# Graph-network layers over edges sorted into blocks of 128 nodes

A Trainium2 kernel in raw Bass, and a series of changes to it. Each change is traced through the code, then its result is given.

The kernel sorts 400000 edges into records grouped by blocks of 128 nodes, then alternates edge passes with dense node steps. An edge pass runs over C = 404 chunks of G = 8 tiles: the sync queue loads records into a ring of four slots, and the vector engine builds one-hot matrices. The tensor engine multiplies those by per-edge values into the PSUM tensor `sums`, and the vector engine adds the sums into `acc` at the block numbers read from `blk`. In the tensor kinds the tensor and scalar engines also run a small network per edge through `front`, `hidden` and `weights`. Counting semaphores such as `weights_made`, `values_made`, `sums_made` and `added` order the engines, with each value computed from the chunk number.

## The inputs

The reference program's inputs, by name, type and shape:

~~~text
x: float32 [12500, 16]
src: int32 [400000]
dst: int32 [400000]
edge_attr_3: float32 [400000, 3]
edge_attr_48: float32 [400000, 48]
edge_attr_8: float32 [400000, 8]
L0_gnn_W1: float32 [64, 32]
L0_gnn_b1: float32 [64]
L0_gnn_W2: float32 [16, 64]
L0_gnn_b2: float32 [16]
L1_gnn_fc0_w1: float32 [48, 48]
L1_gnn_fc0_b1: float32 [48]
L1_gnn_fc0_w2: float32 [48, 320]
L1_gnn_fc0_b2: float32 [320]
L1_gnn_fc1_w1: float32 [48, 48]
L1_gnn_fc1_b1: float32 [48]
L1_gnn_fc1_w2: float32 [48, 320]
L1_gnn_fc1_b2: float32 [320]
L1_gnn_bn0_gs: float32 [16]
L1_gnn_bn0_bs: float32 [16]
L1_gnn_bn0_gv: float32 [4]
L1_gnn_bn1_gs: float32 [16]
L1_gnn_bn1_bs: float32 [16]
L2_gnn_edge_w: float32 [3, 8, 256]
L2_gnn_edge_b: float32 [3, 256]
L2_gnn_root_w: float32 [3, 16, 16]
L2_gnn_root_b: float32 [3, 16]
L2_gnn_bn_gamma: float32 [2, 16]
L2_gnn_bn_beta: float32 [2, 16]
L2_gnn_pred_w: float32 [16, 16]
L2_gnn_pred_b: float32 [16]
L3_gnn_W: float32 [16, 16]
L3_gnn_b: float32 [16]
~~~

## The kernel

This version passes the check below. Parts that the changes do not touch are left out, as marked.

~~~python
from contextlib import ExitStack, contextmanager
import concourse.bass as bass
from concourse import mybir
F32 = mybir.dt.float32
BF16 = mybir.dt.bfloat16
I32 = mybir.dt.int32
ALU = mybir.AluOpType
ACT = mybir.ActivationFunctionType
AX = mybir.AxisListType
P = 128
N = 12500
E = 400000
D = 16
NB = -(-N // P)
LAST = N - (NB - 1) * P
G = 8
RING = 4
C = -(-(E // P + NB) // (G * RING)) * RING
T = C * G
RD = 11
PARTS = 3
RS = 6 + 48 * PARTS // 2
EP = E // P
SG = 25
SC = EP // SG
EPS = 1e-5
TB = 32
def run_chunks(eng, total, ring, body):
    head = ring + total % ring
    for c in range(head):
        body(c, c % ring, c // ring)
    with eng.Fori(0, (total - head) // ring) as i:
        for h in range(head, head + ring):
            body(i * ring + h, h % ring, i + h // ring)
def wait_past(eng, sem, value):
    if not isinstance(value, int) or value > 0:
        eng.wait_ge(sem, value)
def block_numbers(eng, regs, blk, c):
    eng.load(regs, blk[0:1, bass.ds(c * G, G)])
    return [eng.snap(r, min_val=0, max_val=NB - 1) for r in regs]
def split_parts(nc, link, v, parts):
    link(nc.vector.tensor_copy(parts[0], v))
    link(nc.vector.tensor_sub(v, v, parts[0]))
    link(nc.vector.tensor_copy(parts[1], v))
    return nc.vector.tensor_sub(parts[2], v, parts[1])
class Chain:
    def __init__(self, eng, sem, per=0):
        self.eng, self.sem, self.per, self.base, self.n = eng, sem, per, 0, 0
    def turn(self, c):
        self.base, self.n = (c * self.per if self.per else 0), 0
    def link(self, ins):
        ins.then_inc(self.sem, 1)
        self.n += 1
        self.eng.wait_ge(self.sem, self.base + self.n)
    def end(self):
        assert not self.per or self.n == self.per, (self.n, self.per)
@contextmanager
def phase_semaphores(nc, tag):
    with ExitStack() as ctx:
        held = []
        def sem(name):
            held.append(ctx.enter_context(nc.semaphore(f"{tag}_{name}")))
            return held[-1]
        yield sem
        with nc.Block() as block:
            @block.sync
            def _(sp):
                for s in held:
                    sp.sem_clear(s)
def make_consts(nc, ctx):
    k = {}
    for name, shape, dt in (("ident", [P, P], F32), ("identb", [P, P], BF16), ("ones", [P, P], F32),
                            ("before", [P, P], F32), ("iota", [P, P], F32), ("tile_no", [P, TB], F32),
                            ("in_last", [P, 1], F32), ("part", [P, 1], F32)):
        k[name] = ctx.enter_context(nc.sbuf_tensor(name, shape, dt))
    s_fill = ctx.enter_context(nc.semaphore("s_const_fill"))
    with nc.Block() as block:
        @block.gpsimd
        def _(pool):
            nc.gpsimd.memset(k["ident"][:, :], 0.0).then_inc(s_fill, 1)
            nc.gpsimd.memset(k["identb"][:, :], 0.0).then_inc(s_fill, 1)
            nc.gpsimd.memset(k["ones"][:, :], 1.0).then_inc(s_fill, 1)
            nc.gpsimd.memset(k["before"][:, :], 1.0).then_inc(s_fill, 1)
            nc.gpsimd.iota(k["iota"][:, :], [[1, P]], base=0, channel_multiplier=0,
                           allow_small_or_imprecise_dtypes=True).then_inc(s_fill, 1)
            nc.gpsimd.iota(k["tile_no"][:, :], [[1, TB]], base=0, channel_multiplier=TB,
                           allow_small_or_imprecise_dtypes=True).then_inc(s_fill, 1)
            nc.gpsimd.iota(k["part"][:, :], [[1, 1]], base=0, channel_multiplier=1,
                           allow_small_or_imprecise_dtypes=True).then_inc(s_fill, 1)
            pool.wait_ge(s_fill, 7)
            nc.gpsimd.tensor_scalar(k["in_last"][:, :], k["part"][:, :], float(LAST), None, ALU.is_lt)\
# ... lines 92 to 101 left out
def sort_edges(nc, k, src, dst, ea3, ea48, ea8, rec_d, rec_s, blk_dram, blk, deg, rows_out):
# ... lines 103 to 108 left out
    with ExitStack() as ctx:
        sem = ctx.enter_context(phase_semaphores(nc, "sort"))
        def sb(name, shape, dt=F32):
            return ctx.enter_context(nc.sbuf_tensor(name, shape, dt))
# ... lines 113 to 116 left out
        with ExitStack() as ph:
            oh_hi = {q: ph.enter_context(nc.sbuf_tensor(f"oh_hi_{q}", [P, 2, 5, NB], BF16)) for q in keys}
            hist = {q: ph.enter_context(nc.psum_tensor(f"hist_{q}", [P, 512], F32)) for q in keys}
            part = ph.enter_context(nc.psum_tensor("part_base", [P, 2, 256], F32))
            scan = {n: ph.enter_context(nc.sbuf_tensor(f"scan_{n}", [P, NB], F32))
                    for n in ("h", "tiles", "end", "one")}
            tot = ph.enter_context(nc.sbuf_tensor("scan_tot", [P, NB], I32))
            tile_ge = ph.enter_context(nc.sbuf_tensor("tile_ge", [P, TB, NB], F32))
            tile_blk = ph.enter_context(nc.sbuf_tensor("tile_blk", [P, TB], F32))
            tile_blk_i = ph.enter_context(nc.sbuf_tensor("tile_blk_i", [P, 2, TB], I32))
            blank_d = ph.enter_context(nc.sbuf_tensor("blank_d", [P, G, RD], F32))
            blank_s = ph.enter_context(nc.sbuf_tensor("blank_s", [P, G, RS], F32))
# ... lines 129 to 132 left out
            HT = 5
            HC = EP // HT
            with nc.Block() as block:
                @block.sync
                def _(sp):
# ... lines 138 to 143 left out
                    sp.dma_start(rec_s.rearrange("(c p g) f -> p c (g f)", p=P, g=G),
                                 blank_s[:, :, :].rearrange("p g f -> p (g f)").unsqueeze(1)
                                 .to_broadcast([P, C, G * RS])).then_inc(blanks_out, 16)
                    for n, q in enumerate(keys):
                        sp.wait_ge(blk_ready, n + 1)
# ... lines 149 to 156 left out
                def _(pool):
                    nc.gpsimd.memset(blank_d[:, :, :], 0.0).then_inc(blanks_set, 1)
                    nc.gpsimd.memset(blank_s[:, :, :], 0.0).then_inc(blanks_set, 1)
                    pool.wait_ge(blanks_set, 2)
                    nc.gpsimd.memset(blank_d[:, :, 1:2], -1.0).then_inc(blanks_set, 1)
                    nc.gpsimd.memset(blank_s[:, :, 1:2], -1.0).then_inc(blanks_set, 1)
                @block.tensor
                def _(pe):
# ... lines 165 to 177 left out
                    for n, q in enumerate(keys):
# ... lines 179 to 181 left out
                        nc.tensor.matmul(part[:, 1, 0:NB], k["ones"][:, :], scan["h"][:, :],
                                         start=True, stop=True).then_inc(part_ready, 1)
                @block.vector
                def _(dve):
# ... lines 186 to 232 left out
        count = {q: ctx.enter_context(nc.psum_tensor(f"count_{q}", [P, 512], F32)) for q in keys}
# ... lines 234 to 247 left out
        def attr_part(slot, n):
            at = 48 * (1, 0, 2)[n]
            return out_s[:, slot, :, 6:RS].bitcast(BF16)[:, :, at:at + 48]
        with nc.Block() as block:
# ... lines 252 to 277 left out
            def _(act):
                def body(c, slot, turn):
                    act.wait_ge(sq_ready, c + 1)
                    nc.scalar.activation(nrm[:, :], nrm[:, :], ACT.Sqrt).then_inc(norm_ready, 1)
                run_chunks(act, SC, 2, body)
            @block.vector
            def _(dve):
                chain = Chain(dve, rank_chain, per=2 * SG * 2 + 29)
                link = chain.link
                def body(c, slot, turn):
# ... lines 288 to 305 left out
                    for t in range(SG):
                        for q in keys:
                            link(nc.vector.tensor_tensor_reduce(
                                junk[q][:, :], oh[q][:, t, :], place[q][:, :], 1.0, 0.0, ALU.mult,
                                ALU.add, pos[q][:, t:t + 1]))
                            link(nc.vector.tensor_add(place[q][:, :], place[q][:, :], oh[q][:, t, :]))
                    for q in keys:
# ... lines 313 to 321 left out
                        link(nc.vector.tensor_tensor(row[q][:, slot, :], low[q][:, :], pos_i[q][:, :],
                                                     ALU.bitwise_or))
                    link(nc.vector.tensor_copy(out_s[:, slot, :, 0:1].bitcast(I32),
                                               node["d"][:, bass.ds(c * SG, SG)].unsqueeze(2)))
                    link(nc.vector.tensor_copy(out_d[:, slot, :, 0:1].bitcast(I32),
                                               node["s"][:, bass.ds(c * SG, SG)].unsqueeze(2)))
                    link(nc.vector.tensor_scalar(out_s[:, slot, :, 1:2],
                                                 lo["s"][:, bass.ds(c * SG, SG)].unsqueeze(2), 1.0, None,
                                                 ALU.mult))
                    link(nc.vector.tensor_scalar(out_d[:, slot, :, 1:2],
                                                 lo["d"][:, bass.ds(c * SG, SG)].unsqueeze(2), 1.0, None,
                                                 ALU.mult))
                    link(nc.vector.tensor_copy(out_s[:, slot, :, 2:3].bitcast(I32),
                                               row["d"][:, slot, :].unsqueeze(2)))
                    link(nc.vector.memset(out_d[:, slot, :, 10:11], 1.0))
                    dve.wait_ge(norm_ready, c + 1)
                    link(nc.vector.tensor_scalar(nrm[:, :], nrm[:, :], 1e-12, None, ALU.add))
                    link(nc.vector.reciprocal(rcp[:, :], nrm[:, :]))
                    link(nc.vector.tensor_mul(vec[:, slot, :, :], vec[:, slot, :, :],
                                              rcp[:, :].unsqueeze(2).to_broadcast([P, SG, 3])))
                    link(nc.vector.tensor_scalar(out_s[:, slot, :, 3:6], vec[:, slot, :, :], 3.0 ** 0.5,
                                                 None, ALU.mult))
                    dve.sem_inc(rows_ready, 1)
                    chain.end()
                run_chunks(dve, SC, 2, body)
                dve.wait_ge(ohs_used, SC)
                for q in keys:
                    nc.vector.tensor_copy(deg[q][:, :], count[q][:, 0:NB])
            @block.gpsimd
            def _(pool):
                def body(c, slot, turn):
                    pool.wait_ge(rows_ready, c + 1)
                    pool.sem_inc(pool_turn, 1)
                    for t in range(SG):
                        nc.gpsimd.indirect_dma_start(
                            rec_s, bass.IndirectOffsetOnAxis(ap=row["s"][:, slot, t:t + 1], axis=0),
                            out_s[:, slot, t, :], None).then_inc(rows_out[slot], 16)
                        nc.gpsimd.indirect_dma_start(
                            rec_d, bass.IndirectOffsetOnAxis(ap=row["d"][:, slot, t:t + 1], axis=0),
                            out_d[:, slot, t, :], None).then_inc(rows_out[slot], 16)
                run_chunks(pool, SC, 2, body)
                pool.wait_ge(rows_out[0], (SC + 1) // 2 * (2 * SG * 16))
                pool.wait_ge(rows_out[1], SC // 2 * (2 * SG * 16))
def edge_pass(nc, k, tag, kind, rec, rw, table, tw, blk, acc, f, w, rows_in, regs):
    tensor = kind in ("tensor0", "tensor1")
    sheaf = kind == "sheaf"
    ni, no = {"tensor0": (D, 20), "tensor1": (20, D)}.get(kind, (0, 0))
    bank = 512
    with ExitStack() as ctx:
        sem = ctx.enter_context(phase_semaphores(nc, tag))
        def sb(name, shape, dt=F32):
            return ctx.enter_context(nc.sbuf_tensor(f"{tag}_{name}", shape, dt))
        def ps(name, shape, dt=F32):
            return ctx.enter_context(nc.psum_tensor(f"{tag}_{name}", shape, dt))
        recs = sb("recs", [P, RING, G, rw])
        rows = sb("rows", [P, RING, G, tw])
        parted = tensor or sheaf
        onehot = sb("onehot", [P, RING, G, P], BF16 if parted else F32)
        if f == 144:
            sums = ps("sums", [P, 2, 3 * bank])
        else:
            sums = ps("sums", [P, 1 if tensor else 2, bank])
        if parted:
            part = sb("part", [P, 2, PARTS, G, f], BF16)
        def sum_of(par, g):
            at = (g // 3) * bank + (g % 3) * f if f == 144 else g * f
            return sums[:, 0 if tensor else par, at:at + f]
        recs_in = [sem(f"recs_in{r}") for r in range(RING)]
        pool_turn, acc_zero, onehots_made, values_made, sums_made, added = (
            sem("pool_turn"), sem("acc_zero"), sem("onehots_made"), sem("values_made"),
            sem("sums_made"), sem("added"))
        pe_turn = sem("pe_turn")
        if kind == "outer":
            values = sb("values", [P, 2, G, f])
        if tensor:
            attr_t = sb("attr_t", [96, 2, 2, bank], BF16)
            hidden_t = sb("hidden_t", [64, 2, bank])
            prod = sb("prod", [P, 2, 2, no, ni])
            mixed = sb("mixed", [P, G, no])
            values = sb("values", [P, G, f])
            xin = sb("xin", [P, G, 20])
            vsh = sb("vsh", [P, G, 4, 3])
            front = ps("front", [96, 2, 2, bank], BF16)
            hidden = ps("hidden", [48, bank])
            weights = ps("weights", [P, 4, bank])
            attr_tp, attr_copied, hidden_made, hidden_copied, weights_made, weights_used, tensor_chain = (
                sem("attr_tp"), sem("attr_copied"), sem("hidden_made"), sem("hidden_copied"),
                sem("weights_made"), sem("weights_used"), sem("tensor_chain"))
# ... lines 410 to 424 left out
        with nc.Block() as block:
            @block.sync
            def _(sp):
                def body(c, slot, turn):
                    wait_past(sp, added, (c - RING + 1) * G)
                    sp.dma_start(recs[:, slot, :, :],
                                 rec[bass.ds(c * (P * G), P * G), :].rearrange("(p g) f -> p g f", g=G))\
                        .then_inc(recs_in[slot], 16)
                run_chunks(sp, C, RING, body)
# ... lines 434 to 446 left out
            def _(act):
                def tensor_body(c, slot, turn):
                    for h in range(2):
                        act.wait_ge(attr_tp, c * 2 + h + 1)
                        wait_past(act, hidden_made, c * 2 + h - 1)
                        nc.scalar.copy(attr_t[:, h, :, :], front[:, h, :, :]).then_inc(attr_copied, 1)
                    for h in range(2):
                        act.wait_ge(hidden_made, c * 2 + h + 1)
                        wait_past(act, weights_made, c * 4 + 2 * h - 2)
                        nc.scalar.activation(hidden_t[0:48, h, :], hidden[:, :], ACT.Relu,
                                             bias=w["b1"][:, 0:1]).then_inc(hidden_copied, 1)
                def sheaf_body(c, slot, turn):
                    act.wait_ge(oh_turned, c + 1)
                    wait_past(act, hid_made, c * 2)
                    nc.scalar.copy(onehot_t[:, :], turned[:, :]).then_inc(oh_copied, 1)
                    for h in range(2):
                        act.wait_ge(hid_made, c * 2 + h + 1)
                        wait_past(act, refl_made, c)
                        nc.scalar.activation(hid_t[:, h, :], hid_ps[:, h, :], ACT.Relu).then_inc(hid_relu, 1)
                    if not isinstance(c, int) or c > 0:
                        store(c - 1, (slot - 1) % 2)
                def store(c, par):
                    act.wait_ge(values_made, c + 1)
                    act.dma_start(w["msg"][bass.ds(c * (P * G), P * G), :]
                                  .rearrange("(p g) f -> p g f", g=G), values[:, par, :, 1, :])\
                        .then_inc(msg_out[par], 16)
# ... lines 473 to 481 left out
            def _(pe):
                def sum_up(c, slot):
                    par = slot % 2
                    if kind in ("plain", "row"):
                        pe.wait_ge(onehots_made, c + 1)
                    else:
                        pe.wait_ge(values_made, c + 1)
                    wait_past(pe, added, (c if tensor else c - 1) * G)
                    for g in range(G):
                        if parted:
                            for n in range(PARTS):
                                ins = nc.tensor.matmul(sum_of(par, g), onehot[:, slot, g, :],
                                                       part[:, par, n, g, :],
                                                       start=n == 0, stop=n == PARTS - 1)
                        else:
                            vals = rows[:, slot, g, :] if kind in ("plain", "row") else values[:, par, g, :]
                            ins = nc.tensor.matmul(sum_of(par, g), onehot[:, slot, g, :], vals,
                                                   start=True, stop=True)
                    ins.then_inc(sums_made, 1)
                def simple_body(c, slot, turn):
                    pe.wait_ge(rows_in[slot], (turn + 1) * (16 * G))
                    sum_up(c, slot)
                def turn_attrs(c, slot, h):
                    wait_past(pe, attr_copied, c * 2 + h - 1)
                    pe.sem_inc(pe_turn, 1)
                    for g in range(4):
                        parts = recs[:, slot, 4 * h + g, 6:RS].bitcast(BF16)
                        for n in range(2):
                            ins = nc.tensor.transpose(front[:, h, n, g * P:(g + 1) * P],
                                                      parts[:, 48 * n:48 * n + 96], k["identb"][:, :])
                    ins.then_inc(attr_tp, 1)
                def hide(c, h):
                    pe.wait_ge(attr_copied, c * 2 + h + 1)
                    wait_past(pe, hidden_copied, c * 2 + h)
                    pe.sem_inc(pe_turn, 1)
                    for n, (wt, at) in enumerate(((w["w1"][1], 0), (w["w1"][2], 1), (w["w1"][0], 0))):
                        ins = nc.tensor.matmul(hidden[:, :], wt[:, :], attr_t[:, h, at, :],
                                               start=n == 0, stop=n == 2)
                    ins.then_inc(hidden_made, 1)
                def weigh(c, j):
                    if j % 2 == 0:
                        pe.wait_ge(hidden_copied, c * 2 + j // 2 + 1)
                    wait_past(pe, weights_used, c * 4 + j - 1)
                    for t in range(2):
                        g = 2 * j + t
                        ins = nc.tensor.matmul(
                            weights[:, 2 * (j % 2) + t, 0:320],
                            hidden_t[0:49, g // 4, (g % 4) * P:(g % 4 + 1) * P], w["w2"][:, :],
                            start=True, stop=True)
                    ins.then_inc(weights_made, 1)
                def tensor_body(c, slot, turn):
                    rest = not isinstance(c, int) or c > 0
                    pe.wait_ge(recs_in[slot], (turn + 1) * 16)
                    if rest:
                        weigh(c - 1, 0)
                    turn_attrs(c, slot, 0)
                    if rest:
                        weigh(c - 1, 1)
                    turn_attrs(c, slot, 1)
                    if not isinstance(c, int) or c > 1:
                        sum_up(c - 2, (slot - 2) % RING)
                    if rest:
                        weigh(c - 1, 2)
                    hide(c, 0)
                    if rest:
                        weigh(c - 1, 3)
                    hide(c, 1)
                def sheaf_body(c, slot, turn):
                    par = slot % 2
                    pe.wait_ge(onehots_made, c + 1)
                    wait_past(pe, oh_copied, c)
                    for g in range(G):
                        ins = nc.tensor.transpose(turned[:, g * P:(g + 1) * P], onehot[:, slot, g, :],
                                                  k["identb"][:, :])
                    ins.then_inc(oh_turned, 1)
                    if not isinstance(c, int) or c > 1:
                        sum_up(c - 2, (slot - 2) % RING)
                    at = block_numbers(pe, regs["pe"], blk, c)
                    pe.wait_ge(rows_in[slot], (turn + 1) * (16 * G))
                    wait_past(pe, values_made, c - 1)
                    pe.wait_ge(oh_copied, c + 1)
                    for g in range(G):
                        h = g // 4
                        if g % 4 == 0:
                            wait_past(pe, hid_relu, c * 2 + h - 1)
                            pe.sem_inc(pe_turn, 1)
                        own = onehot_t[:, g * P:(g + 1) * P]
                        for n in range(PARTS):
                            nc.tensor.matmul(out_ps[:, par, g * D:(g + 1) * D], own,
                                             w["y"][:, bass.ds(at[g] * (PARTS * D) + n * D, D)],
                                             start=n == 0, stop=n == PARTS - 1)
                        hp = hid_ps[:, h, (g % 4) * P:(g % 4 + 1) * P]
                        for n in range(PARTS):
                            nc.tensor.matmul(hp, w["own"][:, bass.ds(at[g] * (PARTS * P) + n * P, P)], own,
                                             start=n == 0, stop=False)
                        other = rows[:, slot, g, D:tw].bitcast(BF16)
                        for n in range(PARTS):
                            ins = nc.tensor.matmul(hp, other[:, n * P:(n + 1) * P], k["identb"][:, :],
                                                   start=False, stop=n == PARTS - 1)
                        if g % 4 == 3:
                            ins.then_inc(hid_made, 1)
                    for g in range(G):
                        if g % 4 == 0:
                            pe.wait_ge(hid_relu, c * 2 + g // 4 + 1)
                        ins = nc.tensor.matmul(out_ps[:, par, G * D + g * 2 * D:G * D + (g + 1) * 2 * D],
                                               hid_t[:, g // 4, (g % 4) * P:(g % 4 + 1) * P],
                                               w["w2"][:, :], start=True, stop=True)
                    ins.then_inc(refl_made, 1)
                if tensor:
                    run_chunks(pe, C, RING, tensor_body)
                    for j in range(4):
                        weigh(C - 1, j)
                        if j == 1:
                            sum_up(C - 2, (C - 2) % RING)
                    sum_up(C - 1, (C - 1) % RING)
                elif sheaf:
                    run_chunks(pe, C, RING, sheaf_body)
                    sum_up(C - 2, (C - 2) % RING)
                    sum_up(C - 1, (C - 1) % RING)
                else:
                    run_chunks(pe, C, RING, simple_body)
            @block.vector
            def _(dve):
                nc.vector.memset(acc[:, :], 0.0).then_inc(acc_zero, 1)
                if tensor:
                    nc.vector.memset(hidden_t[:, :, :], 1.0).then_inc(acc_zero, 1)
                    dve.wait_ge(acc_zero, 2)
                else:
                    dve.wait_ge(acc_zero, 1)
                adds = Chain(dve, added, per=G)
                def add_up(c, slot):
                    adds.turn(c)
                    blocks = block_numbers(dve, regs["dve"], blk, c)
                    dve.wait_ge(sums_made, c + 1)
                    for g in range(G):
                        at = acc[:, bass.ds(blocks[g] * f, f)]
                        adds.link(nc.vector.tensor_add(at, at, sum_of(slot % 2, g)))
                    adds.end()
                def one_hots(c, slot, turn):
                    dve.wait_ge(recs_in[slot], (turn + 1) * 16)
                    nc.vector.tensor_tensor(onehot[:, slot, :, :],
                                            recs[:, slot, :, 1:2].to_broadcast([P, G, P]),
                                            k["iota"][:, :].unsqueeze(1).to_broadcast([P, G, P]),
                                            ALU.is_equal).then_inc(onehots_made, 1)
                def simple_body(c, slot, turn):
                    one_hots(c, slot, turn)
                    if kind == "outer":
                        dve.wait_ge(rows_in[slot], (turn + 1) * (16 * G))
                        nc.vector.tensor_mul(
                            values[:, slot % 2, :, :].rearrange("p g (a i) -> p g a i", i=D),
                            rows[:, slot, :, :].unsqueeze(2).to_broadcast([P, G, 9, D]),
                            recs[:, slot, :, 2:RD].unsqueeze(3).to_broadcast([P, G, 9, D]))\
                            .then_inc(values_made, 1)
                    if not isinstance(c, int) or c > 0:
                        add_up(c - 1, (slot - 1) % RING)
                chain = Chain(dve, tensor_chain, per={"tensor0": 5, "tensor1": 8}[kind]) if tensor else None
                def tensor_body(c, slot, turn):
                    one_hots(c, slot, turn)
                    dve.wait_ge(rows_in[slot], (turn + 1) * (16 * G))
                    chain.turn(c)
                    x = rows[:, slot, :, :]
                    sh = recs[:, slot, :, 3:6]
                    if kind == "tensor1":
                        chain.link(nc.vector.tensor_copy(xin[:, :, 0:D], rows[:, slot, :, 0:D]))
                        chain.link(nc.vector.tensor_mul(
                            vsh[:, :, :, :], rows[:, slot, :, D:28].rearrange("p g (i c) -> p g i c", c=3),
                            sh.unsqueeze(2).to_broadcast([P, G, 4, 3])))
                        chain.link(nc.vector.tensor_reduce(xin[:, :, D:20], vsh[:, :, :, :], AX.X, ALU.add))
                        chain.link(nc.vector.tensor_scalar(xin[:, :, D:20], xin[:, :, D:20],
                                                           3.0 ** -0.5, None, ALU.mult))
                        x = xin[:, :, :]
                    for j in range(4):
                        dve.wait_ge(weights_made, c * 4 + j + 1)
                        nc.vector.tensor_mul(
                            prod[:, j % 2, :, :, :],
                            weights[:, 2 * (j % 2):2 * (j % 2) + 2, 0:320]
                            .rearrange("p t (i o) -> p t o i", o=no),
                            x[:, 2 * j:2 * j + 2, :].unsqueeze(2).to_broadcast([P, 2, no, ni]))\
                            .then_inc(weights_used, 1)
                        if j == 2 and (not isinstance(c, int) or c > 0):
                            add_up(c - 1, (slot - 1) % RING)
                        dve.wait_ge(weights_used, c * 4 + j + 1)
                        dst = mixed if kind == "tensor0" else values
                        ins = nc.vector.tensor_reduce(dst[:, 2 * j:2 * j + 2, :],
                                                      prod[:, j % 2, :, :, :], AX.X, ALU.add)
                    chain.link(ins)
                    if kind == "tensor0":
                        nc.vector.tensor_copy(values[:, :, 0:D], mixed[:, :, 0:D])
                        chain.link(nc.vector.tensor_tensor(
                            values[:, :, D:28].rearrange("p g (j c) -> p g j c", c=3),
                            mixed[:, :, D:20].unsqueeze(3).to_broadcast([P, G, 4, 3]),
                            sh.unsqueeze(2).to_broadcast([P, G, 4, 3]), ALU.mult))
                    split_parts(nc, chain.link, values[:, :, :],
                                [part[:, slot % 2, n, :, :] for n in range(PARTS)]).then_inc(values_made, 1)
                    chain.end()
                s_chain = Chain(dve, sheaf_chain, per=21) if sheaf else None
                def sheaf_math(c, slot):
                    par = slot % 2
# ... lines 680 to 706 left out
                def sheaf_body(c, slot, turn):
                    one_hots(c, slot, turn)
                    if not isinstance(c, int) or c > 0:
                        if not isinstance(c, int) or c > 2:
                            dve.wait_ge(msg_out[(slot - 1) % 2], turn_of(turn, slot) * 16)
                        sheaf_math(c - 1, (slot - 1) % RING)
                    if not isinstance(c, int) or c > 1:
                        add_up(c - 2, (slot - 2) % RING)
                def turn_of(turn, slot):
                    return turn * 2 + (slot - 1) // 2
                if tensor:
                    run_chunks(dve, C, RING, tensor_body)
                    add_up(C - 1, (C - 1) % RING)
                elif sheaf:
# ... lines 721 to 724 left out
                    add_up(C - 1, (C - 1) % RING)
                else:
                    run_chunks(dve, C, RING, simple_body)
                    add_up(C - 1, (C - 1) % RING)
def node_linear(nc, k, tag, terms, outs, width):
    with ExitStack() as ctx:
        sem = ctx.enter_context(phase_semaphores(nc, tag))
        turned = [ctx.enter_context(nc.psum_tensor(f"{tag}_turned{n}", [P, 2, 512], F32))
                  for n in range(len(terms))]
        lhs = [ctx.enter_context(nc.sbuf_tensor(f"{tag}_lhs{n}", [P, 2, P], F32)) for n in range(len(terms))]
        staged = [ctx.enter_context(nc.sbuf_tensor(f"{tag}_staged{n}", [P, 2, P], F32))
                  for n in range(len(terms))]
        sums = ctx.enter_context(nc.psum_tensor(f"{tag}_sums", [P, 2, 512], F32))
        rows_staged, ones_set, rows_turned, lhs_made, product_made, product_out = (
            sem("rows_staged"), sem("ones_set"), sem("rows_turned"), sem("lhs_made"), sem("product_made"),
            sem("product_out"))
        with nc.Block() as block:
            @block.gpsimd
            def _(pool):
                def body(i, par, turn):
                    wait_past(pool, rows_turned, i - 1)
                    for n, (rows, stride, first, count, _) in enumerate(terms):
                        ins = nc.gpsimd.tensor_copy(staged[n][:, par, 0:count],
                                                    rows[:, bass.ds(i * stride + first, count)])
                    ins.then_inc(rows_staged, 1)
                run_chunks(pool, NB, 2, body)
            @block.tensor
            def _(pe):
                def multiply(i, par):
                    pe.wait_ge(lhs_made, i + 1)
                    wait_past(pe, product_out, i - 1)
                    for n, (_, _, _, _, wt) in enumerate(terms):
                        ins = nc.tensor.matmul(sums[:, par, 0:width], lhs[n][0:wt.shape[0], par, :], wt,
                                               start=n == 0, stop=n == len(terms) - 1)
                    ins.then_inc(product_made, 1)
                def body(i, par, turn):
                    pe.wait_ge(rows_staged, i + 1)
                    wait_past(pe, lhs_made, i - 1)
                    for n, (_, _, _, count, _) in enumerate(terms):
                        ins = nc.tensor.transpose(turned[n][0:count, par, 0:P], staged[n][:, par, 0:count],
                                                  k["ident"][:, :])
                    ins.then_inc(rows_turned, 1)
                    if not isinstance(i, int) or i > 0:
                        multiply(i - 1, 1 - par)
                run_chunks(pe, NB, 2, body)
                multiply(NB - 1, (NB - 1) % 2)
            @block.vector
            def _(dve):
                for t in lhs:
                    nc.vector.memset(t[:, :, :], 1.0).then_inc(ones_set, 1)
                dve.wait_ge(ones_set, len(lhs))
                def body(i, par, turn):
                    dve.wait_ge(rows_turned, i + 1)
                    wait_past(dve, product_made, i - 1)
                    for n, (_, _, _, count, _) in enumerate(terms):
                        ins = nc.vector.tensor_copy(lhs[n][0:count, par, :], turned[n][0:count, par, 0:P])
                    ins.then_inc(lhs_made, 1)
                run_chunks(dve, NB, 2, body)
            @block.scalar
            def _(act):
                def body(i, par, turn):
                    act.wait_ge(product_made, i + 1)
                    for tile, stride, first, src, n in outs:
                        ins = nc.scalar.copy(tile[:, bass.ds(i * stride + first, n)],
                                             sums[:, par, src:src + n])
                    ins.then_inc(product_out, 1)
                run_chunks(act, NB, 2, body)
                act.wait_ge(product_out, NB)
def node_steps(nc, k, tag, steps, store=None):
    with ExitStack() as ctx:
        sem = ctx.enter_context(phase_semaphores(nc, tag))
        part = ctx.enter_context(nc.psum_tensor(f"{tag}_part", [P, 64], F32))
        order, root_ready, root_done, part_ready, part_done, rows_ready, rows_out = (
# ... lines 798 to 807 left out
                    def root(ap):
                        roots.append(ap)
                        dve.sem_inc(root_ready, 1)
                        dve.wait_ge(root_done, len(roots))
                    @staticmethod
                    def total(ap, n):
                        totals.append((ap, n))
                        dve.sem_inc(part_ready, 1)
                        dve.wait_ge(part_done, len(totals))
                        return part[:, 0:n]
# ... lines 818 to 820 left out
            def _(act):
                for n, ap in enumerate(roots):
                    act.wait_ge(root_ready, n + 1)
                    nc.scalar.activation(ap, ap, ACT.Sqrt).then_inc(root_done, 1)
            @block.tensor
            def _(pe):
                for n, (ap, width) in enumerate(totals):
                    pe.wait_ge(part_ready, n + 1)
                    nc.tensor.matmul(part[:, 0:width], k["ones"][:, :], ap, start=True, stop=True)\
                        .then_inc(part_done, 1)
            @block.sync
            def _(sp):
                if store is not None:
                    sp.wait_ge(rows_ready, 1)
                    for n, (dst, src) in enumerate(store):
                        sp.dma_start(dst, src).then_inc(rows_out, 16)
                    sp.wait_ge(rows_out, 16 * len(store))
def layers(nc, x, src, dst, ea3, ea48, ea8, W1, b1, W2, b2, f0w1, f0b1, f0w2, f0b2, f1w1, f1b1, f1w2, f1b2,
           gs0, bs0, gv0, gs1, bs1, ew, eb, rw, rb, gam, bet, pw, pb, W, b, out):
    def dram(name, shape, dt=F32):
        return nc.dram_tensor(name, shape, dt, kind="Internal").ap()
# ... lines 842 to 848 left out
    with ExitStack() as ctx:
        def sb(name, shape, dt=F32):
            return ctx.enter_context(nc.sbuf_tensor(name, shape, dt))
# ... lines 852 to 868 left out
        X, H, S = sb("X", [P, NB * D]), sb("H", [P, NB * D]), sb("S", [P, NB * 28])
        st = [sb(f"st{n}", [P, NB]) for n in range(4)]
        dis = sb("dis", [P, NB])
        s_w, s_wz = ctx.enter_context(nc.semaphore("weights_in")), ctx.enter_context(nc.semaphore("w_zero"))
        regs = {"pe": [nc.tensor.alloc_register(f"pe_block{g}") for g in range(G)],
                "dve": [nc.vector.alloc_register(f"dve_block{g}") for g in range(G)]}
        def v3(t, f=D, first=0, count=None):
            return t[:, 0:NB * f].rearrange("p (b f) -> p b f", f=f)[:, :, first:first + (count or f)]
        def rows_of(ap):
            return ap.rearrange("(b p) f -> p b f", p=P)
        def row1(ap):
            return ap.rearrange("(a n) -> a n", a=1)
        def gathers(name):
            return [ctx.enter_context(nc.semaphore(f"{name}_rows_in{r}")) for r in range(RING)]
        with nc.Block() as block:
            @block.vector
            def _(dve):
                nc.vector.memset(w2t[:, :], 0.0).then_inc(s_wz, 1)
                nc.vector.memset(wpq[:, :], 0.0).then_inc(s_wz, 1)
                nc.vector.memset(X[:, :], 0.0).then_inc(s_wz, 1)
# ... lines 889 to 929 left out
        sort_edges(nc, k, src, dst, ea3, ea48, ea8, rec_d, rec_s, blk_dram, blk, deg,
                   [ctx.enter_context(nc.semaphore(f"sorted_out{h}")) for h in range(2)])
        def split_weights(v):
            for n in range(2):
                v.link(split_parts(nc, v.link, tw1[n][:, :], [t[:, :] for t in tw1p[n]]))
# ... lines 935 to 937 left out
        def bc(stat):
            return stat[:, :].unsqueeze(2).to_broadcast([P, NB, D])
        def feat(row, f=D):
            return row.unsqueeze(1).to_broadcast([P, NB, f])
# ... lines 942 to 970 left out
        def scale0(v):
            vec = nc.vector
            v.link(vec.tensor_add(dis[:, :], deg["s"][:, :], deg["d"][:, :]))
            v.link(vec.tensor_scalar(dis[:, :], dis[:, :], 1e-5, None, ALU.max))
            v.root(dis[:, :])
            v.link(vec.reciprocal(dis[:, :], dis[:, :]))
            v.link(vec.tensor_mul(v3(H), v3(X), bc(dis)))
        node_steps(nc, k, "scale0", scale0, [(rows_of(table0)[:, :, 0:D], v3(H))])
        with ExitStack() as l0:
            acc_d = S[:, 0:NB * D]
            with ExitStack() as l00:
                own = l00.enter_context(nc.sbuf_tensor("own_pq", [P, NB * PARTS * P], BF16))
                y = l00.enter_context(nc.sbuf_tensor("own_y", [P, NB * PARTS * D], BF16))
                def parts_of(t, f):
                    v = t[:, :].rearrange("p (b n f) -> p n b f", n=PARTS, f=f)
                    return [v[:, n, :, :] for n in range(PARTS)]
                for name, at, rows_out in (("pq", 0, [(rows_of(table0)[:, :, D:D + P * PARTS // 2],
                                                       v3(own[:, :].bitcast(F32), P * PARTS // 2))]),
                                           ("qp", P, None)):
                    with ExitStack() as l000:
                        pq = l000.enter_context(nc.sbuf_tensor(name, [P, NB * P], F32))
                        node_linear(nc, k, name, [(X, D, 0, D, wpq[:, at:at + P])], [(pq, P, 0, 0, P)], P)
                        def split_pq(v):
                            v.link(split_parts(nc, v.link, v3(pq, P), parts_of(own, P)))
                            if name == "qp":
                                v.link(split_parts(nc, v.link, v3(H), parts_of(y, D)))
# ... lines 997 to 999 left out
            acc_s = l0.enter_context(nc.sbuf_tensor("acc_s", [P, NB * D], F32))
# ... lines 1001 to 1009 left out
        with ExitStack() as l1:
            acc = l1.enter_context(nc.sbuf_tensor("acc_l1", [P, NB * 28], F32))
            acc1 = l1.enter_context(nc.sbuf_tensor("acc_l1b", [P, NB * D], F32))
# ... lines 1013 to 1046 left out
        with ExitStack() as l2:
            acc = l2.enter_context(nc.sbuf_tensor("acc_l2", [P, NB * 144], F32))
            H2 = l2.enter_context(nc.sbuf_tensor("H2", [P, NB * D], F32))
# ... lines 1050 to 1056 left out
                def end2(v):
                    if not last:
                        norm_batch(v, v3(H2), gamb[n][:, :], betb[n][:, :])
                    v.link(nc.vector.tensor_scalar(H[:, :], H2[:, :], 0.0, None, ALU.max))
                node_steps(nc, k, f"end2_{n}", end2, None if last else [(rows_of(tables[2 + n]), v3(H))])
            node_linear(nc, k, "pred", [(H, D, 0, D, pred_w[:, :])], [(H2, D, 0, 0, D)], D)
            def end3(v):
                v.link(nc.vector.tensor_add(X[:, :], X[:, :], H2[:, :]))
                norm_rows(v, X)
            node_steps(nc, k, "end3", end3)
        node_linear(nc, k, "last", [(X, D, 0, D, last_w[:, :])], [(H, D, 0, 0, D)], D)
        def scale3(v):
            vec = nc.vector
            v.link(vec.tensor_scalar(dis[:, :], deg["d"][:, :], 1.0, None, ALU.add))
            v.root(dis[:, :])
            v.link(vec.reciprocal(dis[:, :], dis[:, :]))
            v.link(vec.tensor_mul(v3(H), v3(H), bc(dis)))
        node_steps(nc, k, "scale3", scale3, [(rows_of(tables[4]), v3(H))])
        with ExitStack() as l3:
            acc = l3.enter_context(nc.sbuf_tensor("acc_l3", [P, NB * D], F32))
# ... lines 1077 to 1087 left out
_INS = ["x", "src", "dst", "edge_attr_3", "edge_attr_48", "edge_attr_8", "L0_gnn_W1", "L0_gnn_b1", "L0_gnn_W2",
# ... lines 1089 to 1092 left out
def kernel(**inputs):
# ... lines 1094 to 1099 left out
    for name in _INS:
        a = _np.ascontiguousarray(inputs[name])
        arrays[f"in_{name}"] = a
        args.append(nc.dram_tensor(f"in_{name}", a.shape, _mybir.dt.from_np(a.dtype), kind="ExternalInput").ap())
    args.append(nc.dram_tensor("out_rows", (N, D), F32, kind="ExternalOutput").ap())
# ... lines 1105 to 1107 left out
~~~

## The check

Each version is built for the chip and then run in the instruction-level simulator with its race detector on. The run must end, and the outputs must be finite and agree with the reference within bounds. A version can fail by a data race (a PSUM bank conflict among them), a semaphore race, a deadlock, NaN or inf, wrong values, a read of memory that it has not written, or a refusal by the build. The simulator fills memory that was never written with NaN and refuses most reads of bytes that still belong to an earlier tile.

## Change 1, to the kernel above

~~~diff
--- before.py
+++ after.py
@@ -658,7 +658,7 @@
                             .rearrange("p t (i o) -> p t o i", o=no),
                             x[:, 2 * j:2 * j + 2, :].unsqueeze(2).to_broadcast([P, 2, no, ni]))\
                             .then_inc(weights_used, 1)
-                        if j == 2 and (not isinstance(c, int) or c > 0):
+                        if j == 0 and (not isinstance(c, int) or c > 0):
                             add_up(c - 1, (slot - 1) % RING)
                         dve.wait_ge(weights_used, c * 4 + j + 1)
                         dst = mixed if kind == "tensor0" else values
~~~

In the tensor kinds, the vector engine now calls `add_up(c - 1, ...)` after the first weight multiply of a chunk instead of after the third. Two things are to be checked: whether the tensor engine reaches `sum_up(c - 1)` without needing a `weights_used` count that comes only after that `add_up`, and whether the tail after `run_chunks` raises `sums_made` in time for the last chunk.

Take chunk 5. The vector engine's first multiply waits for `weights_made` 21 and raises `weights_used` to 21; only then does `add_up(4)` wait for `sums_made` 5. On the tensor engine `sum_up(4)` stands in body 6, behind `weigh(5, 0)` and `weigh(5, 1)`, which wait for `weights_used` 19 and 20. Body 4 of the vector engine supplies both. `sum_up(4)` itself waits for `values_made` 5 and `added` 32, also from body 4. The first wait for 21 is in `weigh(5, 2)`, after `sum_up(4)`, and 21 is raised before `add_up(4)`. No count needed ahead of `sum_up(4)` depends on that `add_up`.

After `run_chunks` the tail issues `weigh(403, 0)`, `weigh(403, 1)` (waiting for `weights_used` 1612), then at `j == 1` `sum_up(402)`, which raises `sums_made` to 403. That is what `add_up(402)` wants after multiply 1613. The multiplies then continue, body 403 raises `values_made` to 404, and the closing `sum_up(403)`, with `added` at 3224, raises `sums_made` to 404 for the last `add_up`.

Verdict: it passes the check.

Result: the version passed the check.

## Change 2, on top of change 1

~~~diff
--- before.py
+++ after.py
@@ -501,51 +501,37 @@
                 def simple_body(c, slot, turn):
                     pe.wait_ge(rows_in[slot], (turn + 1) * (16 * G))
                     sum_up(c, slot)
-                def turn_attrs(c, slot, h):
-                    wait_past(pe, attr_copied, c * 2 + h - 1)
-                    pe.sem_inc(pe_turn, 1)
-                    for g in range(4):
-                        parts = recs[:, slot, 4 * h + g, 6:RS].bitcast(BF16)
-                        for n in range(2):
-                            ins = nc.tensor.transpose(front[:, h, n, g * P:(g + 1) * P],
-                                                      parts[:, 48 * n:48 * n + 96], k["identb"][:, :])
-                    ins.then_inc(attr_tp, 1)
-                def hide(c, h):
-                    pe.wait_ge(attr_copied, c * 2 + h + 1)
-                    wait_past(pe, hidden_copied, c * 2 + h)
-                    pe.sem_inc(pe_turn, 1)
-                    for n, (wt, at) in enumerate(((w["w1"][1], 0), (w["w1"][2], 1), (w["w1"][0], 0))):
-                        ins = nc.tensor.matmul(hidden[:, :], wt[:, :], attr_t[:, h, at, :],
-                                               start=n == 0, stop=n == 2)
-                    ins.then_inc(hidden_made, 1)
-                def weigh(c, j):
-                    if j % 2 == 0:
-                        pe.wait_ge(hidden_copied, c * 2 + j // 2 + 1)
-                    wait_past(pe, weights_used, c * 4 + j - 1)
-                    for t in range(2):
-                        g = 2 * j + t
-                        ins = nc.tensor.matmul(
-                            weights[:, 2 * (j % 2) + t, 0:320],
-                            hidden_t[0:49, g // 4, (g % 4) * P:(g % 4 + 1) * P], w["w2"][:, :],
-                            start=True, stop=True)
-                    ins.then_inc(weights_made, 1)
                 def tensor_body(c, slot, turn):
-                    rest = not isinstance(c, int) or c > 0
                     pe.wait_ge(recs_in[slot], (turn + 1) * 16)
-                    if rest:
-                        weigh(c - 1, 0)
-                    turn_attrs(c, slot, 0)
-                    if rest:
-                        weigh(c - 1, 1)
-                    turn_attrs(c, slot, 1)
-                    if not isinstance(c, int) or c > 1:
-                        sum_up(c - 2, (slot - 2) % RING)
-                    if rest:
-                        weigh(c - 1, 2)
-                    hide(c, 0)
-                    if rest:
-                        weigh(c - 1, 3)
-                    hide(c, 1)
+                    for h in range(2):
+                        wait_past(pe, attr_copied, c * 2 + h - 1)
+                        for g in range(4):
+                            parts = recs[:, slot, 4 * h + g, 6:RS].bitcast(BF16)
+                            for n in range(2):
+                                ins = nc.tensor.transpose(front[:, h, n, g * P:(g + 1) * P],
+                                                          parts[:, 48 * n:48 * n + 96], k["identb"][:, :])
+                        ins.then_inc(attr_tp, 1)
+                    for h in range(2):
+                        pe.wait_ge(attr_copied, c * 2 + h + 1)
+                        wait_past(pe, hidden_copied, c * 2 + h)
+                        pe.sem_inc(pe_turn, 1)
+                        for n, (wt, at) in enumerate(((w["w1"][1], 0), (w["w1"][2], 1), (w["w1"][0], 0))):
+                            ins = nc.tensor.matmul(hidden[:, :], wt[:, :], attr_t[:, h, at, :],
+                                                   start=n == 0, stop=n == 2)
+                        ins.then_inc(hidden_made, 1)
+                    if not isinstance(c, int) or c > 0:
+                        sum_up(c - 1, (slot - 1) % RING)
+                    for j in range(4):
+                        if j % 2 == 0:
+                            pe.wait_ge(hidden_copied, c * 2 + j // 2 + 1)
+                        wait_past(pe, weights_used, c * 4 + j - 1)
+                        for t in range(2):
+                            g = 2 * j + t
+                            ins = nc.tensor.matmul(
+                                weights[:, 2 * (j % 2) + t, 0:320],
+                                hidden_t[0:49, g // 4, (g % 4) * P:(g % 4 + 1) * P], w["w2"][:, :],
+                                start=True, stop=True)
+                        ins.then_inc(weights_made, 1)
                 def sheaf_body(c, slot, turn):
                     par = slot % 2
                     pe.wait_ge(onehots_made, c + 1)
@@ -589,10 +575,6 @@
                     ins.then_inc(refl_made, 1)
                 if tensor:
                     run_chunks(pe, C, RING, tensor_body)
-                    for j in range(4):
-                        weigh(C - 1, j)
-                        if j == 1:
-                            sum_up(C - 2, (C - 2) % RING)
                     sum_up(C - 1, (C - 1) % RING)
                 elif sheaf:
                     run_chunks(pe, C, RING, sheaf_body)
~~~

The tensor engine's `tensor_body` now transposes, hides, sums the previous chunk and weighs the current chunk in one body, replacing the staggered helpers and their tail. Two things are to be checked: whether `sum_up(c - 1, ...)` ahead of the weighing loop leaves no circular wait with `add_up`, and whether `front`, `attr_t`, `hidden_t` and `weights` are each overwritten only after their last reader finishes.

In body 10 `sum_up(9)` waits for `values_made` 10 and `added` 72. Body 9 of the vector engine raises both, and needs from the tensor engine only `sums_made` 9, raised by `sum_up(8)` ahead of body 9's weighing, and `weights_made` 37 to 40 from that weighing. `sum_up(9)` then raises `sums_made` to 10 before `weights_made` reaches 41, so `add_up(9)`, which follows the multiply that waits for 41, finds its count. The closing `sum_up(403)` needs `values_made` 404 and `added` 3224, both from body 403. The order is acyclic.

Each half of `front` is 2 x 512 bf16, one bank, rewritten after `attr_copied` 2c+h-1, the previous copy of that half. `attr_t` waits for `hidden_made` 2c+h-1, its last matmul reader. `hidden` waits for `hidden_copied` 2c+h, every earlier activation. `hidden_t` waits for `weights_made` 4c+2h-2, the second of the two groups reading that half. `weights` waits for `weights_used` 4c+j-1, the multiply two groups back. The Trainium skill's TensorE page has matmuls complete in program order, so an increment on a group's last matmul covers the group.

Verdict: it passes the check.

Result: the version passed the check.

## Change 3, on top of change 2

~~~diff
--- before.py
+++ after.py
@@ -325,12 +325,10 @@
                                                node["d"][:, bass.ds(c * SG, SG)].unsqueeze(2)))
                     link(nc.vector.tensor_copy(out_d[:, slot, :, 0:1].bitcast(I32),
                                                node["s"][:, bass.ds(c * SG, SG)].unsqueeze(2)))
-                    link(nc.vector.tensor_scalar(out_s[:, slot, :, 1:2],
-                                                 lo["s"][:, bass.ds(c * SG, SG)].unsqueeze(2), 1.0, None,
-                                                 ALU.mult))
-                    link(nc.vector.tensor_scalar(out_d[:, slot, :, 1:2],
-                                                 lo["d"][:, bass.ds(c * SG, SG)].unsqueeze(2), 1.0, None,
-                                                 ALU.mult))
+                    link(nc.vector.tensor_copy(out_s[:, slot, :, 1:2],
+                                               lo["s"][:, bass.ds(c * SG, SG)].unsqueeze(2)))
+                    link(nc.vector.tensor_copy(out_d[:, slot, :, 1:2],
+                                               lo["d"][:, bass.ds(c * SG, SG)].unsqueeze(2)))
                     link(nc.vector.tensor_copy(out_s[:, slot, :, 2:3].bitcast(I32),
                                                row["d"][:, slot, :].unsqueeze(2)))
                     link(nc.vector.memset(out_d[:, slot, :, 10:11], 1.0))
@@ -380,12 +378,12 @@
         if f == 144:
             sums = ps("sums", [P, 2, 3 * bank])
         else:
-            sums = ps("sums", [P, 1 if tensor else 2, bank])
+            sums = ps("sums", [P, 2, bank // 2])
         if parted:
             part = sb("part", [P, 2, PARTS, G, f], BF16)
         def sum_of(par, g):
             at = (g // 3) * bank + (g % 3) * f if f == 144 else g * f
-            return sums[:, 0 if tensor else par, at:at + f]
+            return sums[:, par, at:at + f]
         recs_in = [sem(f"recs_in{r}") for r in range(RING)]
         pool_turn, acc_zero, onehots_made, values_made, sums_made, added = (
             sem("pool_turn"), sem("acc_zero"), sem("onehots_made"), sem("values_made"),
@@ -486,7 +484,7 @@
                         pe.wait_ge(onehots_made, c + 1)
                     else:
                         pe.wait_ge(values_made, c + 1)
-                    wait_past(pe, added, (c if tensor else c - 1) * G)
+                    wait_past(pe, added, (c - 1) * G)
                     for g in range(G):
                         if parted:
                             for n in range(PARTS):
@@ -711,7 +709,7 @@
 def node_linear(nc, k, tag, terms, outs, width):
     with ExitStack() as ctx:
         sem = ctx.enter_context(phase_semaphores(nc, tag))
-        turned = [ctx.enter_context(nc.psum_tensor(f"{tag}_turned{n}", [P, 2, 512], F32))
+        turned = [ctx.enter_context(nc.psum_tensor(f"{tag}_turned{n}", [P, 2, P], F32))
                   for n in range(len(terms))]
         lhs = [ctx.enter_context(nc.sbuf_tensor(f"{tag}_lhs{n}", [P, 2, P], F32)) for n in range(len(terms))]
         staged = [ctx.enter_context(nc.sbuf_tensor(f"{tag}_staged{n}", [P, 2, P], F32))
@@ -743,7 +741,7 @@
                     pe.wait_ge(rows_staged, i + 1)
                     wait_past(pe, lhs_made, i - 1)
                     for n, (_, _, _, count, _) in enumerate(terms):
-                        ins = nc.tensor.transpose(turned[n][0:count, par, 0:P], staged[n][:, par, 0:count],
+                        ins = nc.tensor.transpose(turned[n][0:count, par, :], staged[n][:, par, 0:count],
                                                   k["ident"][:, :])
                     ins.then_inc(rows_turned, 1)
                     if not isinstance(i, int) or i > 0:
@@ -759,7 +757,7 @@
                     dve.wait_ge(rows_turned, i + 1)
                     wait_past(dve, product_made, i - 1)
                     for n, (_, _, _, count, _) in enumerate(terms):
-                        ins = nc.vector.tensor_copy(lhs[n][0:count, par, :], turned[n][0:count, par, 0:P])
+                        ins = nc.vector.tensor_copy(lhs[n][0:count, par, :], turned[n][0:count, par, :])
                     ins.then_inc(lhs_made, 1)
                 run_chunks(dve, NB, 2, body)
             @block.scalar
~~~

The change packs both parities of `sums` (except at `f == 144`) and of `turned` into smaller PSUM tensors, gives tensor kinds two `sums` halves with a looser `added` wait, and copies `lo` with `tensor_copy`. Two things are to be checked: whether `sum_up` writes and `add_up` reads never overlap in one bank, and whether transposes into `turned` and copies out of it never do.

`sums` is now 2 x 256 fp32, 2048 bytes, so both parities fill one bank. In the tensor kinds `values_made` c+1 follows `add_up(c - 1)` in the vector body, which keeps the engines apart. In the plain kinds `one_hots(c)` precedes `add_up(c - 1)`, and `sum_up(c)` waits only for `onehots_made` c+1 and `added` (c-1)*8. It can therefore write one half while `add_up(c - 1)` reads the other: a fault.

An earlier one lies in `turned`. At 2 x 128 fp32 its two parities sit side by side in one bank. In `node_linear` with tag `pq`, body 0 transposes into parity 0 and raises `rows_turned` to 1; body 1's `wait_past(pe, lhs_made, i - 1)` has value 0 and emits no wait. Its transpose into parity 1 of `pq_turned0` needs only `rows_staged` 2, while the vector engine, released by `rows_turned` 1, copies parity 0.

Nothing orders these two on partitions 0 to 15, and the Trainium skill's PSUM page says disjoint columns of a bank still collide. This call precedes the store of `table0`'s columns from D on, and `tables[2 + n]` and `tables[4]` come later still, so it is met first.

Verdict: it fails with a data race.

Result: the version failed with a data race.

~~~text
PsumBankConflict: PSUM bank conflict (core 0): DVE READ(pq_turned0) and the earlier PE WRITE(pq_turned0) both use PSUM bank 0, partitions 0-31, and nothing orders them: the earlier instruction is PE instruction #7506 and engine DVE is only synchronized with PE instructions through #7505. Two engines may not access one 2048-byte PSUM bank within the same 32-partition quadrant at the same time, reads included and whether or not their bytes overlap (here partitions 0-15 on PE and 0-15 on DVE): the bank is one single-ported RAM per partition and the hardware does not arbitrate. On trn2 the NEFF runs to completion and NRT reports TRAINIUM_NC_ERROR_TYPE_PSUM_COLLISION (NRT_EXEC_COMPLETED_WITH_ERR, code 1004), a colliding read can return corrupted data and a colliding Activation or DVE write is mostly dropped; measured for every pairing of a PE write, an Activation read or write and a DVE read or write in one block, clean across quadrants and across banks. Order the two with a semaphore wait, or put them on different banks. (neuron-cc's scheduler fences such pairs, in a pass concourse does not run; Tile serializes the accesses to each PSUM bank.)
[cut]
~~~

## Change 4, on top of change 2

~~~diff
--- before.py
+++ after.py
@@ -486,7 +486,7 @@
                         pe.wait_ge(onehots_made, c + 1)
                     else:
                         pe.wait_ge(values_made, c + 1)
-                    wait_past(pe, added, (c if tensor else c - 1) * G)
+                    wait_past(pe, added, (c - 1) * G)
                     for g in range(G):
                         if parted:
                             for n in range(PARTS):
~~~

In `sum_up`, the tensor kinds now wait for `added` to reach `(c - 1) * G` instead of `c * G`, while `sums` keeps its single buffer there. Two things are to be checked: whether `values_made` at `c + 1` implies that `add_up(c - 1)` has finished reading `sums`, and whether the same ordering covers the final `sum_up(C - 1, ...)` after `run_chunks`.

`sum_up(10)` waits for `values_made` 11 and now for `added` 72, where the line asked for 80. `values_made` 11 is raised by the last `tensor_sub` of `split_parts`, at the end of the vector engine's body 10. Earlier in that same body, after the `j == 0` multiply, stands `add_up(9)`: `adds.turn(9)` sets the base to 72, and each of the eight `adds.link` calls makes the engine wait for its own add, the last for `added` 80. The engine goes no further before that add has completed, so `values_made` 11 already implies that all eight reads of chunk 9's `sums` are finished. At c = 0 there is no earlier reader.

After `run_chunks`, `sum_up(403)` waits for `added` 3216 and `values_made` 404. Body 403 raises 404 after `add_up(402)`, whose last link waited for `added` 3224, so the single buffer is free. The only reader left, `add_up(403)`, waits for `sums_made` 404, which `sum_up(403)` raises on its last matmul. Kinds other than the tensor ones keep the wait they had.

Verdict: it passes the check.

Result: the version passed the check.

## Change 5, on top of change 2

~~~diff
--- before.py
+++ after.py
@@ -640,7 +640,7 @@
                             .rearrange("p t (i o) -> p t o i", o=no),
                             x[:, 2 * j:2 * j + 2, :].unsqueeze(2).to_broadcast([P, 2, no, ni]))\
                             .then_inc(weights_used, 1)
-                        if j == 0 and (not isinstance(c, int) or c > 0):
+                        if j == 2 and (not isinstance(c, int) or c > 0):
                             add_up(c - 1, (slot - 1) % RING)
                         dve.wait_ge(weights_used, c * 4 + j + 1)
                         dst = mixed if kind == "tensor0" else values
~~~

In the tensor kinds, the vector engine's call of `add_up(c - 1, ...)` moves from after the first weight multiply of a chunk to after the third. Two things are to be checked: whether the tensor engine can issue the third `weights` group of chunk `c` without waiting on that `add_up`, and whether the single `sums` buffer is read out before `sum_up(c, ...)` overwrites it.

In the tensor engine's body c, `sum_up(c - 1)` precedes the weighing loop. For c = 10 it raises `sums_made` to 10 before `weights_made` reaches 41. The third group, j = 2, waits for `hidden_copied` 22 and `weights_used` 41, the latter raised by the vector engine's first multiply; the fourth waits for 42, raised by the second. `add_up(9)` now follows the third multiply, which raises 43, so neither group needs it. When the vector engine reaches `add_up(9)`, its wait for `sums_made` 10 has already been met by the `sum_up(9)` ahead of the loop. No circle forms.

`sum_up(10)` stands in body 11 and waits for `values_made` 11 and, through `(c if tensor else c - 1) * G`, for `added` 80. `add_up(9)` raises `added` from 72 to 80 with one increment on each of its eight adds, so 80 means the last read of `sums` has completed. After `run_chunks`, `sum_up(403)` waits for `added` 3224, the count at the end of `add_up(402)` in body 403. The single buffer is read out before each overwrite.

Verdict: it passes the check.

Result: the version passed the check.
